# A change to a kernel

A Trainium2 kernel in raw Bass. Each change is traced through the code before it is run; then its result is given, and at the end why.

## The inputs

From the reference program:

~~~python
kernel_name = 'mk_decoder_postln_d1_seqx_r2_952c42'
~~~

The reference program's inputs, by name, type and shape:

~~~text
x: float32 [16, 512, 512]
ctx_1024: float32 [16, 512, 512]
L0_attn_Wqkv: float32 [1536, 512]
L0_attn_Wout: float32 [512, 512]
L0_attn_Wgate: float32 [512, 512]
L0_attn_bgate: float32 [512]
L0_attn_decay_param: float32 [16]
L0_ffn_w_gate: float32 [1536, 512]
L0_ffn_w_up: float32 [1536, 512]
L0_ffn_w_down: float32 [512, 1536]
~~~

## The kernel

This version passes the check below. Parts that the changes do not touch are left out, as marked.

~~~python
import math
import numpy as np
import concourse.bass as bass
from concourse import mybir
from contextlib import ExitStack
F32 = mybir.dt.float32
F32R = mybir.dt.float32r
I16 = mybir.dt.int16
U16 = mybir.dt.uint16
ALU = mybir.AluOpType
ACT = mybir.ActivationFunctionType
AX = mybir.AxisListType
P = 128
NB, T, HID = 16, 512, 512
NH = 16
INNER = 1536
KC = HID // P
# ... lines 18 to 21 left out
WG = 4
NWG = 3 * MT // WG
GM = 4
NG = MT // GM
# ... lines 26 to 37 left out
def wait(eng, sem, value):
    if isinstance(value, int) and value <= 0:
# ... lines 40 to 67 left out
def attention_phase(nc, xT, x, ctx_in, b_gate, decay_in, w_qkv, w_go, w_ffn, w_quant, x2_dram, amax_x2, wide_h, wide_l, pairs):
    with ExitStack() as ctx:
        used = []
        ctx.callback(lambda: (nc.clear_and_free_semaphores(used), nc.all_engine_barrier()))
        def sb(name, shape, dt=F32):
            return ctx.enter_context(nc.sbuf_tensor(name, shape, dt))
        def sem(name):
            return phase_semaphore(nc, used, name)
        qkv_h, qkv_l = (w[:].rearrange("p (k g c) -> p k g c", g=3, c=T) for w in (wide_h, wide_l))
        gate_h, gate_l = (w[:].rearrange("p (m c) -> p m c", c=T) for w in (wide_h, wide_l))
# ... lines 78 to 108 left out
        ident_f = ident_r[:].bitcast(F32)
# ... lines 110 to 137 left out
        first_rows = qks
        qk_ps = pairs[0:2]
        v_ps = [pairs[2][:, 0], pairs[2][:, 1]]
        mix_ps = [pairs[3][:, 0], pairs[3][:, 1]]
        den_bank = qk_ps[0][:, 0, 0:TT * NH].rearrange("p (j h) -> p j h", h=NH)
        turn_bank = qk_ps[0][0:2 * NH, 1]
        carry_bank = mix_ps[0][:]
        bc_bank = qk_ps[1][:, 0]
        turn_banks = [qk_ps[0][:, 0], qk_ps[0][:, 1], qk_ps[1][:, 0], qk_ps[1][:, 1], v_ps[1][:], v_ps[0][:]]
# ... lines 147 to 155 left out
        xh_ready, xl_ready = sem("xh_ready"), sem("xl_ready")
# ... lines 157 to 182 left out
        with nc.Block() as block:
            @block.sync
            def _(sp):
                def load_xt(b, k):
                    wait(sp, xl_ready, 4 * b + k - 1)
# ... lines 188 to 203 left out
                def step(s, par, nxt, piece=None):
                    sp.dma_start(csq[:, 1 - par], ctx_in[s]).then_inc(ctx_landed, 16)
                    if isinstance(s, int) and s == NB - 1:
# ... lines 207 to 219 left out
                    if isinstance(s, int) and s == NB - 1:
# ... lines 221 to 223 left out
                        sp.dma_start(first_rows[:], x2_dram[0]).then_inc(rows_in, 16)
                    sp.wait_ge(norm_ready[1], TT * s)
                    sp.dma_start(x2_dram[s - 1], xrow[:]).then_inc(x2_stored, 16)
                    if not (isinstance(s, int) and s == NB - 1):
# ... lines 228 to 258 left out
            def _(pool):
# ... lines 260 to 301 left out
            def _(act):
                def weights_high(i):
                    act.wait_ge(w_in[i], 16)
                    if i < KC:
                        act.activation(qkv_h[:, :, :, i * P:(i + 1) * P], stage_qkv[i], ACT.Copy).then_inc(wah_ready, 1)
                    else:
                        act.activation(go_h[:, :, i - KC], stage_go[i - KC], ACT.Copy).then_inc(wah_ready, 1)
                def turned_high(tiles):
                    for n in tiles:
                        act.wait_ge(w_turned, n + 1)
                        act.activation(gate_h[:, n], turn_banks[n % 6], ACT.Copy).then_inc(w_high, 1)
                def split_x(b, tiles=range(KC)):
                    if 0 in tiles:
                        wait(act, v_ready, KC * b)
                    for k in tiles:
                        act.wait_ge(xt_in[k % 2], 16 * (2 * b + k // 2 + 1))
                        act.activation(xh[:, k], xt_raw[:, k % 2], ACT.Copy).then_inc(xh_ready, 1)
                def front_tile(b, c, par):
# ... lines 320 to 322 left out
                    act.activation(phi[:, c % 2], qk_ps[c % 2][:], ACT.Relu, scale=-1.0).then_inc(neg_ready, 1)
                    act.wait_ge(neg_ready, n + 1)
                    act.activation(phi[:, c % 2], phi[:, c % 2], ACT.Exp, scale=-1.0).then_inc(e_ready, 1)
                    act.wait_ge(v_ready, n + 1)
                    act.activation(v_sb[:, par, c], v_ps[c % 2][:], ACT.Copy).then_inc(v_copied, 1)
                def normalise(n, s):
                    act.wait_ge(nmr_ready[n], s)
                    for j in range(TT):
                        act.activation(xrow[:, j], xrow[:, j], ACT.Identity, scale=rstd[n][:, j:j + 1],
# ... lines 332 to 339 left out
                def gate_tanh(s, m):
                    act.wait_ge(gate_ready, KC * (s - 1) + m + 1)
                    bank = mix_ps[(m + 1) % 2]
                    act.activation(bank[:], bank[:], ACT.Tanh, scale=0.5,
                                   bias=half_bg[:, m:m + 1]).then_inc(tanh_ready, 1)
                def step(s, par, front, back, nxt, due=True):
# ... lines 346 to 363 left out
                    if back:
                        for m in range(KC):
                            act.wait_ge(mixed, KC * (s - 1) + m + 1)
                            act.activation(ah[:, m], att[:, m], ACT.Copy).then_inc(mh_ready, 1)
# ... lines 368 to 379 left out
                    if front:
# ... lines 381 to 383 left out
                        act.activation(csq_h[:], csq[:, 1 - par, TT - 1], ACT.Copy).then_inc(sqh_ready, 1)
                    if nxt:
                        split_x(s + 1, (2, 3))
                    if front:
                        act.wait_ge(turned_ready, s + 1)
                        act.activation(rec_turned[:], turn_bank, ACT.Copy).then_inc(rec_turned_ready, 1)
                    if back:
                        squares(0, s, (2, 3))
                    if front:
                        for c in range(KC):
                            act.wait_ge(o_ready, KC * s + c + 1)
                            act.activation(ah[:, c], att[:, c], ACT.Copy).then_inc(oh_ready, 1)
# ... lines 396 to 405 left out
                def last_normalise(n, j):
                    act.wait_ge(last_nmr, LAST.index((n, j)) + 1)
                    act.activation(last_rows[:, j], last_rows[:, j], ACT.Identity, scale=rstd[n][:, j:j + 1],
                                   bias=nmr[n][:, j:j + 1]).then_inc(norm_ready[n], 1)
                def last_step():
# ... lines 411 to 418 left out
                    for m in range(KC):
                        act.wait_ge(mixed, KC * (NB - 1) + m + 1)
                        act.activation(ah[:, m], att[:, m], ACT.Copy).then_inc(mh_ready, 1)
# ... lines 422 to 445 left out
                act.activation(dtmp2[:], dtmp[:], ACT.Tanh, scale=0.5).then_inc(const_act, 1)
# ... lines 447 to 457 left out
            def _(dve):
# ... lines 459 to 485 left out
                def split_x(b, tiles=range(KC)):
                    for k in tiles:
                        dve.wait_ge(xh_ready, KC * b + k + 1)
                        dve.tensor_tensor(xl[:, k], xt_raw[:, k % 2], xh[:, k].bitcast(F32),
                                          ALU.subtract).then_inc(xl_ready, 1)
                def front_phi(b, c):
# ... lines 492 to 494 left out
                    dve.scalar_tensor_tensor(phi[:, sl], qk_ps[sl][:], 0.0, phi[:, sl], ALU.max, ALU.add).then_inc(phi_ready, 1)
# ... lines 496 to 691 left out
                def turned_low(tiles):
                    for n in tiles:
                        dve.wait_ge(w_high, n + 1)
                        dve.tensor_tensor(gate_l[:, n], turn_banks[n % 6], gate_h[:, n].bitcast(F32),
# ... lines 696 to 777 left out
                split_x(0, (0, 1))
                weights_low(0)
                split_x(0, (2, 3))
                weights_low(1)
                weights_low(2)
                dve.wait_ge(small_in, 32)
                dve.tensor_scalar(half_bg[:], half_bg[:], 0.5, None, ALU.mult).then_inc(const_dve, 1)
                dve.wait_ge(const_act, 1)
                dve.tensor_scalar(decay[:], dtmp2[:], 0.5, 0.5, ALU.mult, ALU.add).then_inc(const_dve, 1)
                dve.wait_ge(const_dve, 2)
                dve.tensor_scalar(decay[:], decay[:], 1e-8, None, ALU.max).then_inc(const_dve, 1)
                dve.wait_ge(const_pool, NPOOL)
                dve.tensor_tensor_scan(stripf, c09[:, 0:1].to_broadcast([P, P]), stripf, 0.0,
                                       ALU.mult, ALU.add).then_inc(const_dve, 1)
                dve.wait_ge(const_dve, 4)
                dve.tensor_copy(strip_h[:], stripf).then_inc(const_dve, 1)
                dve.tensor_copy(ident_r[:], ident).then_inc(const_dve, 1)
                dve.tensor_tensor(head_bc[:], bc_high, bc_low, ALU.add).then_inc(const_dve, 1)
                dve.wait_ge(const_dve, 7)
                dve.tensor_tensor(strip_l[:], stripf, strip_h[:].bitcast(F32), ALU.subtract).then_inc(const_dve, 1)
                weights_low(3)
                step(0, 0, True, False, True, due=False)
                step(1, 1, True, True, True, due=False, piece=-1)
                for b in range(FIRST, NB - 1):
                    step(b, b % 2, True, True, True, piece=b - FIRST)
                step(NB - 1, 1, True, True, False)
# ... lines 804 to 812 stand in the diff
                        if between:
                            between(k)
                        mm = pe.matmul(out, sl_, mh, start=False, stop=(k == n - 1))
                    return mm
                def w_tile(g, m):
                    cols = slice(m * P, (m + 1) * P)
                    wah, wal = (qkv_h[:, :, g], qkv_l[:, :, g]) if g < 3 else (go_h[:, :, g - 3], go_l[:, :, g - 3])
                    return [(wah[:, k, cols], wal[:, k, cols]) for k in range(KC)]
                x_halves = [(xh[:, k], xl[:, k]) for k in range(KC)]
                a_halves = [(ah[:, k], al[:, k]) for k in range(KC)]
                def qkv(b, c):
# ... lines 824 to 835 stand in the diff
                def gate(s):
                    pe.wait_ge(ol_ready, KC * s)
                    for m in range(KC):
                        if m >= 2:
                            pe.wait_ge(gated, KC * (s - 1) + m - 1)
                        product(mix_ps[(m + 1) % 2][:], w_tile(3, m), a_halves).then_inc(gate_ready, 1)
                def project(s, tiles, between=None):
                    if 0 in tiles:
                        pe.wait_ge(ml_ready, KC * s)
                    for j in tiles:
                        if j == 0:
                            pe.wait_ge(gated, KC * (s - 1) + 3)
                        elif j == 1:
                            pe.wait_ge(scanned, TT * s)
                        else:
                            pe.wait_ge(y_ready[0], TT * (s - 1) + j - 1)
                        stat = [tuple(h[:, k].rearrange("p (q j) -> p j q", j=TT)[:, j] for h in (ah, al)) for k in range(KC)]
                        mov = [(go_h[:, k, 1], go_l[:, k, 1]) for k in range(KC)]
                        product(mix_ps[(j + 1) % 2][:], stat, mov, between).then_inc(proj_ready, 1)
                def denominators(s):
                    pe.wait_ge(qks_summed, (KC - 1) * (s + 1))
                    for j in range(TT):
                        mm = pe.matmul(den_bank[:, j], qks[:, 0, j * P:(j + 1) * P], head_sum[:], start=True, stop=True)
                    mm.then_inc(den_ready, 1)
                def turn_reciprocals(s):
                    pe.wait_ge(recl_ready, s + 1)
                    for j in range(TT):
                        mm = pe.matmul(turn_bank[:, j * P:(j + 1) * P], rec_halves[:, j], ident_r[:], start=True, stop=True)
                    mm.then_inc(turned_ready, 1)
                def broadcast(s):
                    pe.wait_ge(rec_turned_ready, s + 1)
                    pe.wait_ge(phi_ready, KC * (s + 1))
                    pe.matmul(bc_bank, head_bc[:], rec_turned[:], start=True, stop=True).then_inc(bc_ready, 1)
                def unread(n):
                    for _ in range(n):
                        pe.matmul(mix_ps[0][:], qkv_h[:, 0, 0, 0:P], qkv_h[:, 0, 0], start=True, stop=True)
                def context_carry(s):
                    pe.wait_ge(sql_ready, s)
                    pe.wait_ge(gated, KC * s)
                    product(carry_bank, [(strip_h[:], strip_l[:])], [(csq_h[:], csq_l[:])]).then_inc(carry_ready, 1)
                def turn_weights(tiles):
                    for n in tiles:
                        if n % WG == 0:
                            pe.wait_ge(group_in[n // WG], 16)
                        if n >= 6:
                            pe.wait_ge(w_low, n - 5)
                        elif n == 2:
                            pe.wait_ge(o_ready, KC * NB)
                        for k in range(KC):
                            cols = slice(k * P, (k + 1) * P)
                            mm = pe.transpose(turn_banks[n % 6][:, cols], group_raw[n // WG][:, n % WG, cols], ident_f)
                        mm.then_inc(w_turned, 1)
                def turn_rows():
                    pe.wait_ge(rows_in, 16)
# ... lines 890 to 896 stand in the diff
                        qkv(s, 0)
                    if not front:
                        turn_weights(range(0, 6))
                    if back:
                        gate(s)
                    if not front:
                        turn_weights(range(6, 12))
                    if front:
                        qkv(s, 1)
                    if back:
                        context_carry(s)
                    if front:
                        qkv(s, 2)
                        qkv(s, 3)
                    if back:
                        project(s, (0,))
                    if front and back:
                        project(s, (1,), lambda k: denominators(s) if k == 2 else None)
                        project(s, (2,))
                        project(s, (3,), lambda k: turn_reciprocals(s) if k == 1 else None)
                    elif back:
                        project(s, (1, 2, 3))
# ... lines 919 to 927 stand in the diff
                        broadcast(s)
                step(0, True, False)
                pe.wait_ge(wal_ready, KC + 2)
                with pe.Fori(0, (NB - 2) // 2) as i:
                    for u in range(2):
                        step(2 * i + 1 + u, True, True)
                step(NB - 1, True, True)
                step(NB, False, True)
                turn_rows()
NCH = NB * 3
CH = 4 * T
QUICK = 2
NS = 2 * NB
NNEW = 6
def quantizer(dve, scale, inv, amax, sem, count):
    dve.tensor_scalar(scale, amax, 1.0 / QMAX16, TINY, ALU.mult, ALU.max).then_inc(sem, 1)
    dve.wait_ge(sem, count + 1)
    dve.reciprocal(inv, scale).then_inc(sem, 1)
    dve.wait_ge(sem, count + 2)
    return count + 2
def ffn_phase(nc, x2_dram, w_ffn, w_ffn_t, q_dram, up_dram, gate_dram, gs_dram, amax_x2, wide_h, wide_l, pairs, out):
    SILU_SURE = 0.28
    with ExitStack() as ctx:
        used = []
        ctx.callback(lambda: (nc.clear_and_free_semaphores(used), nc.all_engine_barrier()))
        def sb(name, shape, dt=F32):
            return ctx.enter_context(nc.sbuf_tensor(name, shape, dt))
        def sem(name):
            return phase_semaphore(nc, used, name)
        wh, wl = (w[:].rearrange("p (m k n) -> p m k n", k=KC, n=P) for w in (wide_h, wide_l))
# ... lines 958 to 960 left out
        q16 = sb("ff_q16", [P, 2, KC, T], I16)
# ... lines 962 to 1004 left out
        banks = [pairs[i // 2][:, i % 2] for i in range(8)]
        out_ps = banks[2:8]
        s_x, inv_x, s_u, inv_u, s_g, inv_g, s_gs, inv_gs, gs_factor, s_o, inv_o, o_factor = (
# ... lines 1008 to 1020 left out
        ints_ready, rows_ready, hi_ready, lo_ready = sem("ff_ints_ready"), sem("ff_rows_ready"), sem("ff_hi_ready"), sem("ff_lo_ready")
# ... lines 1022 to 1053 left out
        with nc.Block() as block:
            @block.sync
            def _(sp):
# ... lines 1057 to 1066 left out
                def turn_free(s, par, stores):
                    wait(sp, lo_ready, KC * (s - 1))
                    sp.wait_ge(q_stored[par], stores)
                def turn(b, par):
                    sp.dma_start_transpose(q16[:, par], q_dram[:, b]).then_inc(q_in[par], 16)
                def stores_of(b, par):
                    return 16 * (b // 2 + 1) if isinstance(b, int) else 16 * ((b - par) >> 1) + 16
                def load_new(i):
                    sp.dma_start(w_new, w_ffn[i + NG]).then_inc(new_in, 16)
                def store_new(i):
                    sp.wait_ge(copied, GM * (i + 1))
                    sp.dma_start(w_ffn_t[i + NG], w_turned).then_inc(new_stored, 16)
                def gate_step(b, par, turns=True, stores=True, loads=True, old=None, new=None):
                    for g in range(NG):
                        if g == 0 and old is not None:
                            store_new(old)
                        if g == 0 and new is not None:
                            load_new(new)
                        if g == 0 and turns:
                            turn_free(b + 1, 1 - par, stores_of(b + 1, 1 - par))
                        sp.wait_ge(evacuated, GM * (NG * b + g + 1))
                        sp.dma_start(gate_dram[NG * b + g], group[:, g]).then_inc(stored[g], 16)
                        if g == 0 and turns:
                            turn(b + 1, 1 - par)
                        if g == 1 and stores:
                            store_rows(b + 2, par)
                            if loads:
                                load_x2(b + 3, 1 - par)
                        if g == 1 and not turns:
# ... lines 1096 to 1110 stand in the diff
                        sp.wait_ge(evacuated, GM * (NG * (NB + b) + g + 1))
                        sp.dma_start(up_dram[t], group[:, g]).then_inc(stored[g], 16)
                        if not ahead and g == 2:
                            load_weights(2 * NG + 2)
                load_x2(0, 0)
                store_rows(0, 0)
                load_x2(1, 1)
                load_x2(2, 0)
                store_rows(1, 1)
                gate_step(0, 0)
                gate_step(1, 1, new=0)
                gate_step(2, 0)
                with sp.Fori(1, NNEW) as i:
                    gate_step(2 * i + 1, 1, old=i - 1, new=i)
                    gate_step(2 * i + 2, 0)
                gate_step(NB - 3, 1, loads=False, old=NNEW - 1)
                sp.wait_ge(new_stored, 16 * NNEW)
                load_weights(3)
                load_weights(4)
                gate_step(NB - 2, 0, stores=False)
                turn_free(NB, 0, 16 * (NB // 2))
                turn(0, 0)
                gate_step(NB - 1, 1, turns=False, stores=False)
                for g in range(NG):
# ... lines 1135 to 1142 stand in the diff
                    for u in range(2):
                        up_step(2 * i + 1 + u, (1 + u) % 2, True)
                up_step(NB - 1, 1, False)
                def load_up_first(g):
                    sp.wait_ge(sr_ready, NCH - NG + g + 1)
                    sp.dma_start(raw[:, g], up_dram[g]).then_inc(d_up_in[g], 16)
                load_up_first(0)
                for g in range(NG):
                    sp.wait_ge(gs_stored[g], 16 * NB)
                    sp.wait_ge(stored[g], 16 * NS)
                gs_chunks = gs_dram.rearrange("b g p c -> (b g) p c")
                def load_gs(b, g):
                    sp.dma_start(gs16[:, g], gs_dram[b, g]).then_inc(d_gs_in[g], 16)
                sp.wait_ge(cells_known, 1)
                places = [sp.value_load(best_at[0:1, n:n + 1], min_val=0, max_val=NCH * GM - 1) for n in range(QUICK)]
                for n in range(QUICK):
                    chunk = nc.s_assert_within(places[n] >> 2, 0, NCH - 1, skip_runtime_bounds_check_because=(
                        "a cell below NCH * GM shifted by two is below NCH"))
                    cols = bass.ds((places[n] & 3) * T, T)
                    sp.dma_start(cand_up[:, n], up_dram[chunk, :, cols]).then_inc(cand_in, 16)
                    sp.dma_start(cand_g[:, n], gs_chunks[chunk, :, cols]).then_inc(cand_in, 16)
                load_up_first(1)
                load_up_first(2)
                every = all_needed(sp)
                with sp.If(every > 0):
                    sp.dma_start(group[:, 0], gate_dram[0]).then_inc(a_in, 16)
# ... lines 1169 to 1192 left out
                def down_loads(b, par, k, ahead):
# ... lines 1194 to 1196 left out
                    if ahead:
# ... lines 1198 to 1213 left out
            def _(pool):
# ... lines 1215 to 1228 left out
                def round_sigmoid(b, par, g, first=False):
                    t = NG * b + g
                    pool.wait_ge(sig_ready, t + 1)
                    if not (first and g < 2):
# ... lines 1233 to 1236 left out
                def up_step(b, par, ahead):
                    for g in range(NG):
                        if g < NG - 1:
                            round_sigmoid(b, par, g + 1, isinstance(b, int) and b == 0)
                        elif ahead:
                            round_sigmoid(b + 1, 1 - par, 0)
                round_sigmoid(0, 0, 0, True)
                up_step(0, 0, True)
                with pool.Fori(0, (NB - 2) // 2) as i:
                    for u in range(2):
                        up_step(2 * i + 1 + u, (1 + u) % 2, True)
                up_step(NB - 1, 1, False)
# ... lines 1249 to 1266 left out
                    pool.tensor_tensor(rstd[:], var_eps[:], mhalf[:], ALU.pow).then_inc(rstd_ready, 1)
                pool.wait_ge(o_max_part, 1)
                pool.partition_all_reduce(amax_o[:], amax_o[:], P, bass.bass_isa.ReduceOp.max).then_inc(o_reduced, 1)
                pool.wait_ge(up16_ready, 2)
                round_up(0, 0, 2)
                for g in range(NG):
                    round_up(1, 1, g)
                with pool.Fori(1, NB // 2) as i:
                    for u in range(2):
                        for g in range(NG):
                            round_up(2 * i + u, u, g)
                            if g == 0:
                                root(2 * i + u - 2)
                root(NB - 2)
                for j in range(TT):
                    pool.wait_ge(ve_ready, NB + j)
                    pool.tensor_tensor(rstd[:, j:j + 1], var_eps[:, j:j + 1], mhalf[:, j:j + 1], ALU.pow).then_inc(rstd_ready, 1)
            @block.scalar
            def _(act):
                def weights_high(i):
                    act.wait_ge(w_in[(i - NG) % 2], 16 * ((i - NG) // 2 + 1))
                    act.wait_ge(out_ready, MT * (NB * (i // NG) - 1) + GM * (i % NG + 1))
                    act.activation(group_of(wh, i), w_stage[:, (i - NG) % 2], ACT.Copy).then_inc(wh_ready, 1)
                def round_rows(b, par):
                    act.wait_ge(x2_in[par], 16 * (b // 2 + 1) if isinstance(b, int) else 16 * ((b - par) >> 1) + 16)
                    if not (isinstance(b, int) and b < 2):
# ... lines 1293 to 1299 stand in the diff
                def high(s, par):
                    act.wait_ge(q_in[par], 16 * (s // 2 + par) if isinstance(s, int) else 16 * ((s - par) >> 1) + 16 * par)
                    for c in range(KC):
                        act.activation(hi[:, par, c], q16[:, par, c], ACT.Copy).then_inc(hi_ready, 1)
                def evacuate(s, par, g, tiles):
                    for m in tiles:
                        n = MT * s + GM * g + m
                        act.wait_ge(out_ready, n + 1)
                        act.activation(group[:, g, m * T:(m + 1) * T], out_ps[(GM * g + m) % 6][:], ACT.Copy,
                                       scale=s_x).then_inc(evacuated, 1)
                def copy_turned(i, tiles):
                    for n in tiles:
                        act.wait_ge(turned, GM * i + n + 1)
                        act.activation(w_turned[:, n], banks[n % 2][:], ACT.Copy).then_inc(copied, 1)
                def gate_step(b, par, rows=True, ahead=True, first=False, new=None, old=None):
                    for g in range(NG):
                        if not first:
                            act.wait_ge(stored[g], 16 * b)
                            act.wait_ge(gate_max_ready, 2 * (NG * (b - 1) + g) + 2)
                        if g == NG - 1 and new is not None:
                            evacuate(b, par, g, (0, 1))
                            if old is not None:
                                act.wait_ge(new_stored, 16 * (old + 1))
                            copy_turned(new, (0, 1))
                            evacuate(b, par, g, (2, 3))
                            copy_turned(new, (2, 3))
# ... lines 1326 to 1331 left out
                        if not ahead:
                            weights_high(NG + g)
                def gate_chunk_16(b, par, g, first=False):
                    t = NG * b + g
                    act.wait_ge(raw_in[g], 16 * (b + 1))
                    if not (first and g < 2):
                        act.wait_ge(gs_ready, t - 1)
                    act.activation(g16[:, (NG * par + g) % 2], raw[:, g], ACT.Copy, scale=inv_g).then_inc(g16_ready, 1)
                def gate_chunk_sigmoid(b, par, g):
                    t = NG * b + g
                    act.wait_ge(g16_ready, t + 1)
                    act.activation(raw[:, g], g16[:, (NG * par + g) % 2], ACT.Sigmoid, scale=s_g).then_inc(sig_ready, 1)
                def magnitude(t, par, g, cols=slice(0, CH)):
                    act.activation(up_abs[:, (NG * par + g) % 2, cols], group[:, g, cols], ACT.Abs).then_inc(abs_ready, 1)
                def up_step(b, par, ahead, first=False):
                    for g in range(NG):
                        t = NG * b + g
                        nb, npar, ng = (b, par, g + 1) if g < NG - 1 else (b + 1, 1 - par, 0)
                        act.wait_ge(stored[g], 16 * (NB + b))
                        if first:
                            act.wait_ge(gate_max_ready, 2 * (NG * (NB - 1) + g) + 2)
                        else:
                            act.wait_ge(up_max_ready, t - 2)
                        if first and g == 0:
                            evacuate(NB, par, g, (0, 1))
                            act.wait_ge(top_ready, 1)
                            act.activation(top_sig[:], top16[:, 0:1], ACT.Sigmoid, scale=s_g).then_inc(top_sig_ready, 1)
                            evacuate(NB, par, g, (2,))
                            gate_chunk_16(0, 0, 0, True)
                            evacuate(NB, par, g, (3,))
                            gate_chunk_sigmoid(0, 0, 0)
                            gate_chunk_16(0, 0, 1, True)
                            act.wait_ge(evacuated, GM * (NG * NB + 1))
                            magnitude(0, 0, 0)
                            gate_chunk_sigmoid(0, 0, 1)
                        elif g == NG - 1 and not ahead:
                            act.wait_ge(search_ready, GM * (t - 1))
                            for m in range(GM):
                                evacuate(NB + b, par, g, (m,))
                                act.wait_ge(evacuated, GM * (NG * (NB + b) + g) + m + 1)
                                magnitude(t, par, g, slice(m * T, (m + 1) * T))
                        else:
                            evacuate(NB + b, par, g, (0, 1))
                            gate_chunk_16(nb, npar, ng, first and ng > 0)
                            evacuate(NB + b, par, g, (2,))
                            gate_chunk_sigmoid(nb, npar, ng)
                            evacuate(NB + b, par, g, (3,))
                            act.wait_ge(evacuated, GM * (NG * (NB + b) + g + 1))
                            wait(act, search_ready, GM * (t - 1))
                            magnitude(t, par, g)
                        if g == 0 and ahead:
                            high(NB + b + 1, 1 - par)
                        if not ahead:
                            weights_high(2 * NG + g)
# ... lines 1386 to 1396 left out
                gate_step(0, 0, first=True)
# ... lines 1398 to 1404 left out
                gate_step(NB - 1, 1, rows=False, ahead=False)
                up_step(0, 0, True, True)
                with act.Fori(0, (NB - 2) // 2) as i:
                    for u in range(2):
                        up_step(2 * i + 1 + u, (1 + u) % 2, True)
                up_step(NB - 1, 1, False)
                every = all_needed(act)
                with act.If(every > 0):
                    def gate_again(inc16, incsig, ready16, k, src):
                        act.activation(g16[:, 0], src, ACT.Copy, scale=inv_g).then_inc(inc16, 1)
                        act.wait_ge(ready16, k)
                        act.activation(src, g16[:, 0], ACT.Sigmoid, scale=s_g).then_inc(incsig, 1)
# ... lines 1417 to 1420 left out
                    with act.Fori(0, NCH) as t:
                        act.wait_ge(b_in, 32 * t + 32)
                        act.activation(g16[:, 1], group[:, 1], ACT.Copy, scale=inv_u).then_inc(b_u16, 1)
                        gate_again(b_g16, b_sig, b_g16, t + 1, group[:, 0])
                with act.Else():
                    act.wait_ge(cand_in, 32 * QUICK)
                    act.activation(cand_u[:].rearrange("p n t -> p (n t)"), cand_up[:].rearrange("p n t -> p (n t)"), ACT.Copy,
                                   scale=inv_u).then_inc(cand_ready, 1)
                def normalise(b, par):
                    act.wait_ge(nmr_ready, b + 1)
                    for j in range(TT):
                        cols = slice(j * HID, (j + 1) * HID)
                        act.activation(x2_res[:, par, cols], x2_res[:, par, cols], ACT.Identity, scale=rstd[:, j:j + 1],
# ... lines 1434 to 1436 left out
                def oh_first():
                    for j in range(TT):
                        rows = slice(j * P, (j + 1) * P)
                        act.wait_ge(o16_ready, j + 1)
                        act.activation(hi[:, 0, :, rows], o16[:, 0].bitcast(I16).rearrange("p (k t) -> p k t", t=T)[:, :, rows],
                                       ACT.Copy).then_inc(oh_ready, 1)
                def oh_chunk(b, par, g):
                    t = NG * b + g
                    if isinstance(b, int) and t == 0:
# ... lines 1446 to 1448 left out
                    if not (isinstance(b, int) and b == 0 and g < 2):
                        act.wait_ge(part_used, TT * (t - 1))
                    sl = (NG * par + g) % 2
                    act.activation(flat(hi[:, sl]), o16[:, sl].bitcast(I16), ACT.Copy).then_inc(oh_ready, 1)
# ... lines 1453 to 1464 left out
                for j in range(TT):
                    cols = slice(j * HID, (j + 1) * HID)
                    act.wait_ge(nmr_ready, NB + j)
                    act.activation(x2_res[:, 1, cols], x2_res[:, 1, cols], ACT.Identity, scale=rstd[:, j:j + 1],
# ... lines 1469 to 1472 left out
            def _(dve):
# ... lines 1474 to 1477 left out
                def low(s, par):
                    for c in range(KC):
                        dve.wait_ge(hi_ready, KC * s + c + 1)
                        dve.tensor_tensor(lo[:, par, c], q16[:, par, c], hi[:, par, c].bitcast(F32),
                                          ALU.subtract).then_inc(lo_ready, 1)
                def gate_step(b, par, ahead, new=None, half=None):
                    for g in range(NG):
# ... lines 1485 to 1493 left out
                        if not ahead:
# ... lines 1495 to 1498 left out
                def gated(b, par, g, after=None):
# ... lines 1500 to 1502 left out
                    if not (isinstance(b, int) and b == 0):
# ... lines 1504 to 1517 left out
                def up_step(b, par, ahead, first=False):
                    for g in range(NG):
                        t = NG * b + g
                        if g == 1 and ahead:
                            low(NB + b + 1, 1 - par)
                        pb, ppar, pg = (b, par, g - 1) if g > 0 else (b - 1, 1 - par, NG - 1)
                        if first and g == 0:
                            gated(b, par, g)
                            continue
                        dve.wait_ge(evacuated, GM * (NG * (NB + pb) + pg + 1))
                        dve.tensor_reduce(up_max[:, bass.ds(t - 1, 1)], group[:, pg], AX.X, ALU.max,
                                          apply_absolute_value=True).then_inc(up_max_ready, 1)
                        gated(b, par, g, t - 1)
                        for m in range(GM):
                            search(ppar, pg, m)
                        keep_cells(t - 1, ppar, pg)
                        if not ahead and g == 1:
                            weights_low(2 * NG)
# ... lines 1536 to 1538 left out
                dve.reciprocal(inv_x, s_x).then_inc(scale_ready, 1)
# ... lines 1540 to 1570 left out
                up_step(0, 0, True, True)
                with dve.Fori(0, (NB - 2) // 2) as i:
                    for u in range(2):
                        up_step(2 * i + 1 + u, (1 + u) % 2, True)
                up_step(NB - 1, 1, False)
# ... lines 1576 to 1667 left out
                def product(b, par, g):
                    t = NG * b + g
                    sl = (NG * par + g) % 2
                    dve.wait_ge(d_gs_in[g], 16 * (b + 1))
                    dve.wait_ge(up16_ready, t + 1)
                    if not (isinstance(b, int) and t < 2):
                        dve.wait_ge(ol_ready, t + TT - 2)
                    dve.scalar_tensor_tensor(o16[:, sl].bitcast(I16), gs16[:, g], o_factor, up16[:, sl],
                                             ALU.mult, ALU.mult).then_inc(o16_ready, 1)
# ... lines 1677 to 1695 left out
                def sums(b, par, k):
                    dve.wait_ge(d_x2_in[par], 16 * (k + 1))
                    for j in range(TT):
# ... lines 1699 to 1701 left out
                        dve.scalar_tensor_tensor(x2_res[:, par, cols], banks[TT * par + j][:], s_o, x2_res[:, par, cols],
# ... lines 1703 to 1712 left out
                def last_sums():
                    dve.wait_ge(d_x2_in[1], 16 * (NB // 2))
                    for j in range(TT):
# ... lines 1716 to 1718 left out
                        dve.scalar_tensor_tensor(x2_res[:, 1, cols], banks[TT + j][:], s_o, x2_res[:, 1, cols],
# ... lines 1720 to 1733 left out
                def down_step(b, par, k=None, bias=True, ahead=True):
                    product(b, par, 1)
                    if not isinstance(b, int) or b > 0:
                        ol_chunk(b, par, 0)
                    if k is not None and bias:
                        norm_bias(b - 2)
                    product(b, par, 2)
                    ol_chunk(b, par, 1)
                    if k is not None:
                        sums(b - 1, 1 - par, k)
                    if ahead:
                        product(b + 1, 1 - par, 0)
                    ol_chunk(b, par, 2)
                first_chunk()
                down_step(0, 0)
                down_step(1, 1, 0, False)
                down_step(2, 0, 0)
                down_step(3, 1, 1)
                with dve.Fori(2, NB // 2 - 1) as i:
                    for u in range(2):
                        down_step(2 * i + u, u, i - 1 + u)
                down_step(NB - 2, 0, NB // 2 - 2)
                down_step(NB - 1, 1, NB // 2 - 1, ahead=False)
                norm_bias(NB - 2)
                last_sums()
            @block.tensor
            def _(pe):
                def tile(s, par, m, first):
# ... lines 1762 to 1767 stand in the diff
                        mm = pe.matmul(o, wl[:, m, k], hi[:, par, k], start=False, stop=(k == KC - 1))
                    mm.then_inc(out_ready, 1)
                def turn(i, tiles):
                    for n in tiles:
                        if n > 1:
                            pe.wait_ge(copied, GM * i + n - 1)
                        for k in range(KC):
# ... lines 1775 to 1781 stand in the diff
                            turn(new, (0, 1))
                        if weights is not None and m % GM == 0:
                            pe.wait_ge(wl_ready, weights + m // GM + 1)
# ... lines 1785 to 1790 stand in the diff
                    step(2 * i + 1, 1)
                    step(2 * i + 2, 0, new=i)
                for b in range(NB - 3, NB):
                    step(b, b % 2)
                step(NB, 0, weights=0)
                step(NB + 1, 1)
                with pe.Fori(NB // 2 + 1, NB) as i:
                    for u in range(2):
                        step(2 * i + u, u)
                def down_step(b, par):
                    for g in range(NG):
                        sl = (NG * par + g) % 2
                        t = NG * b + g
                        if not isinstance(b, int) or t > 0:
                            pe.wait_ge(ol_ready, t + TT)
                        if g == 0 and (not isinstance(b, int) or b > 1):
                            pe.wait_ge(sum_ready, TT * (b - 1))
                        for j in range(TT):
                            if isinstance(b, int) and t == 0:
                                pe.wait_ge(ol_ready, j + 1)
                            rows = slice(j * P, (j + 1) * P)
                            o = banks[TT * par + j][:].rearrange("p (m n) -> p m n", n=P)
                            for k in range(KC):
                                mh, ml = (w[:, g * KC:(g + 1) * KC, k] for w in (wh, wl))
                                pe.matmul(o, hi[:, sl, k, rows], mh, start=(g == 0 and k == 0), stop=False)
                                pe.matmul(o, hi[:, sl, k, rows], ml, start=False, stop=False)
                                mm = pe.matmul(o, lo[:, sl, k, rows], mh, start=False, stop=(g == NG - 1 and k == KC - 1))
                            mm.then_inc(part_used, 1)
# ... lines 1819 to 1825 left out
def decoder(nc, xT, x, ctx_in, w_qkv, w_go, w_ffn, b_gate, decay, out):
# ... lines 1827 to 1835 left out
    with ExitStack() as ctx:
        amax_x2 = ctx.enter_context(nc.sbuf_tensor("amax_x2", [P, 1], F32))
        wide_h = ctx.enter_context(nc.sbuf_tensor("wide_h", [P, KC * 3 * T], F32R))
        wide_l = ctx.enter_context(nc.sbuf_tensor("wide_l", [P, KC * 3 * T], F32R))
        pairs = [ctx.enter_context(nc.psum_tensor(f"pair{i}", [P, 2, T], F32)) for i in range(4)]
        attention_phase(nc, xT, x, ctx_in, b_gate, decay, w_qkv, w_go, w_ffn, w_quant, x2_dram, amax_x2, wide_h, wide_l, pairs)
        ffn_phase(nc, x2_dram, w_ffn, w_ffn_t, q_dram, up_dram, gate_dram, gs_dram, amax_x2, wide_h, wide_l, pairs, out)
# ... lines 1843 to 1870 left out
~~~

## The check

Each version is built for the chip and then run in the instruction-level simulator with its race detector on. The run must end, and the outputs must be finite and agree with the reference within bounds. A version can fail by a data race, a semaphore race, a deadlock, NaN or inf, wrong values, a read of memory that it has not written, or a refusal by the build. The simulator fills memory that was never written with NaN and refuses most reads of bytes that still belong to an earlier tile.

## Change 1, to the kernel above

~~~diff
--- before.py
+++ after.py
@@ -804,9 +804,11 @@
                 last_step()
             @block.tensor
             def _(pe):
-                def product(out, stat, mov, between=None):
+                def product(out, stat, mov, between=None, ahead=None):
                     n = len(stat)
                     for k in range(n):
+                        if ahead:
+                            ahead(k)
                         (sh, sl_), (mh, ml) = stat[k], mov[k]
                         pe.matmul(out, sh, mh, start=(k == 0), stop=False)
                         pe.matmul(out, sh, ml, start=False, stop=False)
@@ -824,12 +826,14 @@
                     n = KC * b + c
                     if isinstance(b, int) and b == 0:
                         pe.wait_ge(wal_ready, c + 1)
-                    if c == 0:
+                    first = isinstance(b, int) and n == 0
+                    if c == 0 and not first:
                         pe.wait_ge(xl_ready, KC * (b + 1))
                     wait(pe, phi_ready, n - 1)
                     if c == 1:
                         wait(pe, o_ready, KC * b)
-                    product(qk_ps[c % 2][:, 0], w_tile(0, c), x_halves)
+                    product(qk_ps[c % 2][:, 0], w_tile(0, c), x_halves,
+                            ahead=(lambda k: pe.wait_ge(xl_ready, k + 1)) if first else None)
                     product(qk_ps[c % 2][:, 1], w_tile(1, c), x_halves).then_inc(qk_ready, 1)
                     wait(pe, v_copied, n - 1)
                     product(v_ps[c % 2][:], w_tile(2, c), x_halves).then_inc(v_ready, 1)
@@ -890,7 +894,7 @@
                     pe.wait_ge(w_low, 10)
                     for k in range(KC):
                         for j in range(TT):
-                            mm = pe.transpose(turn_banks[k][:, j * P:(j + 1) * P], first_rows[:, j, k * P:(k + 1) * P], ident_f)
+                            mm = pe.transpose(turn_banks[(k + 2) % KC][:, j * P:(j + 1) * P], first_rows[:, j, k * P:(k + 1) * P], ident_f)
                     mm.then_inc(rows_turned, 1)
                 def step(s, front, back):
                     if front:
@@ -919,9 +923,9 @@
                     else:
                         pe.wait_ge(const_pool, NPOOL)
                         pe.wait_ge(const_dve, 8)
-                        unread(14)
+                        unread(20)
                         denominators(s)
-                        unread(6)
+                        unread(20)
                         turn_reciprocals(s)
                         unread(2)
                     if front:
@@ -1096,15 +1100,15 @@
                             load_weights(5)
                 def load_gate(b, g):
                     sp.dma_start(raw[:, g], gate_dram[NG * b + g]).then_inc(raw_in[g], 16)
-                def up_step(b, par, ahead):
+                def up_step(b, par, ahead, turns=True):
                     for g in range(NG):
                         t = NG * b + g
                         if ahead:
-                            if g == 0:
+                            if g == 0 and turns:
                                 turn_free(NB + b + 1, 1 - par, 16 * (NB // 2))
                             sp.wait_ge(sr_ready, t + 1)
                             load_gate(b + 1, g)
-                            if g == 0:
+                            if g == 0 and turns:
                                 turn(b + 1, 1 - par)
                         sp.wait_ge(gs_ready, t + 1)
                         sp.dma_start(gs_dram[b, g], gs16[:, g]).then_inc(gs_stored[g], 16)
@@ -1135,8 +1139,11 @@
                     sp.wait_ge(stored[g], 16 * NB)
                 sp.wait_ge(rows_ready, NB)
                 for g in range(NG):
+                    if g == NG - 1:
+                        turn_free(NB + 1, 1, 16 * (NB // 2))
                     load_gate(0, g)
-                up_step(0, 0, True)
+                turn(1, 1)
+                up_step(0, 0, True, turns=False)
                 load_weights(6)
                 load_weights(7)
                 with sp.Fori(0, (NB - 2) // 2) as i:
@@ -1293,7 +1300,7 @@
                         act.wait_ge(q_stored[par], 16 * (b // 2) if isinstance(b, int) else 16 * ((b - par) >> 1))
                     act.activation(q_rows[par], x2[:, par], ACT.Copy, scale=inv_x).then_inc(rows_ready, 1)
                 def first_ints(k):
-                    act.activation(q16[:, 0, k], banks[k], ACT.Copy, scale=inv_x).then_inc(ints_ready, 1)
+                    act.activation(q16[:, 0, k], banks[(k + 2) % KC], ACT.Copy, scale=inv_x).then_inc(ints_ready, 1)
                 def first_high(k):
                     act.wait_ge(ints_ready, k + 1)
                     act.activation(hi[:, 0, k], q16[:, 0, k], ACT.Copy).then_inc(hi_ready, 1)
@@ -1762,6 +1769,8 @@
                     if not (first and m < 6):
                         pe.wait_ge(evacuated, MT * s + m - 5)
                     for k in range(KC):
+                        if first and m == 0:
+                            pe.wait_ge(lo_ready, k + 1)
                         o = out_ps[m % 6][:]
                         pe.matmul(o, wh[:, m, k], hi[:, par, k], start=(k == 0), stop=False)
                         pe.matmul(o, wh[:, m, k], lo[:, par, k], start=False, stop=False)
@@ -1775,7 +1784,8 @@
                             mm = pe.transpose(banks[n % 2][:, k * P:(k + 1) * P], w_new[:, n, k * P:(k + 1) * P], ident)
                         mm.then_inc(turned, 1)
                 def step(s, par, weights=None, first=False, new=None):
-                    pe.wait_ge(lo_ready, KC * (s + 1))
+                    if not first:
+                        pe.wait_ge(lo_ready, KC * (s + 1))
                     for m in range(MT):
                         if new is not None and m == MT - 2:
                             pe.wait_ge(deq_ready, new + 1)
@@ -1785,6 +1795,10 @@
                         tile(s, par, m, first)
                     if new is not None:
                         turn(new, (2, 3))
+                def unread(n):
+                    for _ in range(n):
+                        pe.matmul(out_ps[5], wide_h[:, 0:P], wide_h[:, 0:T], start=True, stop=True)
+                unread(8)
                 step(0, 0, first=True)
                 pe.wait_ge(ident_ready, 2)
                 with pe.Fori(0, NNEW) as i:
~~~

### Trace

1. The hunks in order.
- (a) `product` gains `ahead`, called before each k.
- (b) `qkv`: for b=0, c=0 the wait `xl_ready >= 4` becomes four waits k+1 inside the first product; this touches `xh`, `xl` and `qk_ps[0][:, 0]`.
- (c) `turn_rows`: destination `turn_banks[(k + 2) % KC]`.
- (d) `unread` counts go 14→20 and 6→20, writing `mix_ps[0]`.
- (e) SP `up_step` gains `turns`.
- (f) `turn_free(NB + 1, 1, ...)` and `turn(1, 1)` move ahead of `up_step(0, ...)`; this touches `q16[:, 1]` and `q_in[1]`.
- (g) `first_ints` reads `banks[(k + 2) % KC]`.
- (h) `tile` gets per-k waits on `lo_ready` for the first tile, and `step` skips its wait when `first`.
- (i) `unread(8)` in the FFN phase writes `out_ps[5]` and reads `wide_h`.

2. Hunk (a). `project` passes `between` as the fourth positional argument, and `ahead` is fifth, so `between` still binds correctly. The other callers pass three positional arguments. `ahead=None` skips the call.

3. Hunk (b), values. `first` is `isinstance(b, int) and n == 0`. In the loop b is symbolic, so the test short-circuits to False and the wait `KC * (b + 1)` remains. For b=15, n=60 and the wait is 64. For b=0, c=0: k=0 waits 1, then 2, 3, 4. Could PE read an `xl[:, k]` or `xh[:, k]` not yet written? DVE writes `xl[:, k]` with `.then_inc(xl_ready, 1)` after `xh_ready >= k + 1`, in k order. A count of k+1 therefore proves both halves of chunk k. The second product and `v_ps` follow the wait of 4 on the same queue. For c=1..3 at b=0 PE has already passed 4.

4. Weights under the earlier start: `pe.wait_ge(wal_ready, c + 1)` still precedes it. `weights_high(0)` writes columns 0..127 for every k and g, which is what `w_tile(0, 0)` reads. Could the finer waits close a cycle? DVE runs `split_x(0, (0, 1))`, `weights_low(0)`, `split_x(0, (2, 3))`; SP loads k=2 once `xl_ready >= 1`. The ACT split for b=0 has `v_ready` at 0, which is skipped. None of these needs PE, so no cycle exists.

5. Hunks (c) and (g), the mapping. `turn_banks[0..3]` are `pairs[0][:,0]`, `pairs[0][:,1]`, `pairs[1][:,0]`, `pairs[1][:,1]`; FFN `banks[0..3]` are the same four. Chunk 0 goes to bank 2, 1 to 3, 2 to 0, 3 to 1. `first_ints(k)` reads 2, 3, 0, 1 for k=0..3 into `q16[:, 0, k]`. Writer and reader agree, and the shape is unchanged.

6. Does the rotated write meet weights still being read? The last tiles 6..9 occupy banks 0..3. `pe.wait_ge(w_low, 10)` means tiles 0..9 have had their low halves taken, each after `w_high`. Tiles 10 and 11 sit in `turn_banks[4]` and `[5]`, which are in pair 2. All four destinations are free before the first transpose, so their order is immaterial. No printed line waits on `rows_turned`; its count of one is unchanged.

7. Hunk (d). `unread` writes only `mix_ps[0]` with `start=True`. It runs in `step(0, True, False)`, after `qkv(0, 3)` waited for `wal_ready` 4, so all 512 columns of `qkv_h[:, 0, 0]` are written. Nothing printed reads `mix_ps[0]` in step 0, and its next use, `context_carry(1)` or `gate(1)`, is on PE with `start` at k=0. More of the same instruction brings no new access.

8. Hunk (h), the central question: can tile 0 overwrite a bank that ACT is still reading? `out_ps = banks[2:8]`, so tile m=0 writes bank 2. At k=0 it waits for `lo_ready >= 1`. DVE's `low` waits `hi_ready >= 1`; `first_high(0)` waits `ints_ready >= 1`; `first_ints(0)` has then finished reading bank 2. ACT may still read banks 0 and 1, which are separate banks. The Trainium skill's PSUM page warns that any two engines on the same bank and quadrant collide, so the bank number decides this, and it is distinct. Tile 1 writes bank 3 after tile 0's k=3 passed `lo_ready >= 4`, when every `first_ints` is done. Tiles 2..5 write banks 4..7. With the old order chunk 2 would have been in bank 2; the rotation removes that.

9. Operands of tile 0: for k, `hi[:, 0, k]` precedes `lo[:, 0, k]` through `hi_ready`, and the wait k+1 precedes all three matmuls. `lo_ready` has DVE's `low` as its visible incrementer, one chunk at a time. The DVE call for s=0 is in lines left out, but the old wait of 4 already needed four increments. Other steps keep `KC * (s + 1)`.

10. Hunk (i). `out_ps[5]` is `banks[7]`, an AP of 128 by 512 fp32, one full bank. The operands are F32R in SBUF, 128 stationary columns and 512 moving, as legal as the attention `unread`. Is `wide_h` written? `gate_h[:, 0]` is columns 0..511, filled by `turned_high` tile 0, and PE passed `w_low >= 10` before the phase ended. Could `weights_high(NG)` overwrite it meanwhile? With MT=12 that waits for `out_ready >= 12 * 15 + 4 = 184`, counted by later PE matmuls, and the Trainium skill's TensorE page states that matmuls complete in program order.

11. `banks[7]` was `mix_ps[1]` in the attention phase. Its readers belong to that phase, closed by `nc.all_engine_barrier()` in the callback. In the FFN, tile 5 is its first printed use, with `start=(k == 0)`, so the junk is overwritten and its written-bits cleared. ACT's first reads go to banks 0..3, so no collision arises.

12. Hunks (e) and (f). MT=12, GM=4, NG=3. SP now issues `load_gate(0, 0)`, `load_gate(0, 1)`, waits, then `load_gate(0, 2)` and `turn(1, 1)`. `turn_free(17, 1, 128)` waits `lo_ready >= 4 * 16 = 64` and `q_stored[1] >= 128`. `q16[:, 1]` was last used by step 15: ACT `high(15)` then DVE `low(15)`, whose last increment makes 64. So the buffer is free, and all eight parity-1 stores to `q_dram` have landed.

13. Can that wait hang? SP has already waited for `stored[g] >= 16 * NB`, which needs step 15 evacuated, and PE's step 15 waited for `lo_ready >= 64`. It is already met.

14. Count of turns on `q_in[1]`: s=1,3,..,15 gives 128, then `turn(1, 1)` gives 144. `high(17, 1)` waits `16 * (8 + 1) = 144`. Exactly one `turn(1, 1)` exists, since `turns=False` drops the old one with its own `turn_free`. The previous transposition on `q_in[1]` ended before `high(15)`, so increments do not mix. The dropped order after `sr_ready >= 1` protected `raw`, and `load_gate(1, 0)` keeps that wait. Both transposes come from SP, one stream.

15. Weighing: no fault was found. The riskiest new access is tile 0 writing bank 2 while `first_ints` is still going on other chunks; `banks[(k + 2) % KC]` with `pe.wait_ge(lo_ready, k + 1)` closes it. Next is the early `turn(1, 1)`, closed by `lo_ready >= 64`. The residual doubt lies in omitted lines that might touch bank 7 or banks 0..3 by number. The forecast is a pass.

Verdict before the run: it passes the check (chance of passing: 90 in 100).

### Result

The version passed the check. It also gave the right result on a Trainium2 chip.

## Why change 1 passed

A near version failed with a data race:

~~~text
PsumBankConflict: PSUM bank conflict (core 0): PE WRITE(pair1) and the earlier Activation READ(pair1) both use PSUM bank 2, partitions 0-31, and nothing orders them: the earlier instruction is Activation instruction #775 and engine PE is only synchronized with Activation instructions through #774.
Prior Instruction I-6872 : ACT Activation out=[dt.int16@ff_q16_set+1024:[[4096, 128], [1, 512]]] in=[dt.float32@pair1_set:[[1024, 128], [1, 512]], 0, dt.float32@ff_scales_set+1:[[12, 128], [1, 1]], 0] func=ActivationFunctionType.Copy  update:S[ff_ints_ready]++1
[cut]
~~~

From that version to this one:

~~~diff
--- before.py
+++ after.py
@@ -895,5 +895,5 @@
                     for k in range(KC):
                         for j in range(TT):
-                            mm = pe.transpose(turn_banks[k][:, j * P:(j + 1) * P], first_rows[:, j, k * P:(k + 1) * P], ident_f)
+                            mm = pe.transpose(turn_banks[(k + 2) % KC][:, j * P:(j + 1) * P], first_rows[:, j, k * P:(k + 1) * P], ident_f)
                     mm.then_inc(rows_turned, 1)
                 def step(s, front, back):
@@ -1301,5 +1301,5 @@
                     act.activation(q_rows[par], x2[:, par], ACT.Copy, scale=inv_x).then_inc(rows_ready, 1)
                 def first_ints(k):
-                    act.activation(q16[:, 0, k], banks[k], ACT.Copy, scale=inv_x).then_inc(ints_ready, 1)
+                    act.activation(q16[:, 0, k], banks[(k + 2) % KC], ACT.Copy, scale=inv_x).then_inc(ints_ready, 1)
                 def first_high(k):
                     act.wait_ge(ints_ready, k + 1)
@@ -1796,4 +1796,8 @@
                     if new is not None:
                         turn(new, (2, 3))
+                def unread(n):
+                    for _ in range(n):
+                        pe.matmul(out_ps[5], wide_h[:, 0:P], wide_h[:, 0:T], start=True, stop=True)
+                unread(8)
                 step(0, 0, first=True)
                 pe.wait_ge(ident_ready, 2)
~~~

The riskiest place is the first FFN tile. The change lets it start after `pe.wait_ge(lo_ready, k + 1)` at k=0 instead of after a count of 4. Tile m=0 writes `out_ps[0]`, which is `banks[2]`, the first half of `pairs[1]`. A count of 1 proves that chunk 0 has gone through `first_ints`, `first_high` and `low`, and not that chunk 2 has.

In the passing version `banks[(k + 2) % KC]` makes chunk 0 the one read from bank 2, so the count of 1 covers that read. `turn_rows` writes with the same rotation. Tile 1 writes bank 3 only after tile 0 has waited for 4.

The near version read `banks[k]`. Its message names an Activation read of `pair1` into `ff_q16_set+1024`, which is 2 × 512, chunk 2, in PSUM bank 2. PE was synchronised only through #774, and the read is #775. The part of the message shown does not print the PE instruction; it is likely tile 0's first matmul.

The deciding rule is in the message and in the Trainium skill's PSUM page: two engines on one bank and quadrant must be ordered. The wait counts come from the code. `unread(8)` writes `banks[7]` and has no part in this order. The near version on a chip: not run.

The trace in hindsight. Step 8 decided it: it matched tile 0's bank to chunk 0 and stated that "With the old order chunk 2 would have been in bank 2", which is the near version's fault. 

Recounted: `lo_ready` 4 × 16 = 64, `q_in[1]` 8 × 16 + 16 = 144, `out_ready` 12 × 15 + 4 = 184.

Step 13 tests only `lo_ready`. The other wait, `q_stored[1]` at 128, was already met by `turn_free` before `turn(b + 1, 1 - par)` for block 15.

Steps 10 and 12 take MT=12, whose line is left out. Step 4 rests partly on the unprinted body of `weights_low`, step 9 on the unprinted call for s=0. The pass settles the doubt about omitted users of banks 0 to 3 and 7 in the simulator; the chip run gave the right result.

To carry over. When a wait for all chunks is split into waits per chunk, check that the PSUM bank the consumer writes first is the one whose evacuation the first count proves, and that the producer and the reader of the chunks use the same bank mapping.
